# A change to a kernel

A Trainium2 kernel in raw Bass. Each change is traced through the code before it is run; then its result is given, and at the end why.

## The inputs

From the reference program:

~~~python
kernel_name = 'mk_decoder_preln_d1_seqx_r8_82e9e4'
~~~

The reference program's inputs, by name, type and shape:

~~~text
x: float32 [32, 128, 128]
ctx_1024: float32 [32, 128, 128]
L0_attn_W_qk: float32 [128, 1024]
L0_attn_b_qk: float32 [1024]
L0_attn_W_v: float32 [128, 512]
L0_attn_b_v: float32 [512]
L0_attn_W_out: float32 [512, 128]
L0_attn_b_out: float32 [128]
L0_attn_ln_gamma: float32 [128]
L0_attn_ln_beta: float32 [128]
L0_ffn_w1: float32 [512, 128]
L0_ffn_conv_w: float32 [512, 1, 3]
L0_ffn_conv_b: float32 [512]
L0_ffn_w2: float32 [128, 512]
~~~

## The kernel

This version passes the check below. Parts that the changes do not touch are left out, as marked.

~~~python
import concourse.bass as bass
from concourse import mybir
from contextlib import ExitStack
F32 = mybir.dt.float32
F32R = mybir.dt.float32r
BF16 = mybir.dt.bfloat16
ALU = mybir.AluOpType
ACT = mybir.ActivationFunctionType
AX = mybir.AxisListType
def decoder_layer_kernel(nc, x, ctx_in, w_qk, b_qk, w_v, b_v, w_out, b_out, ln_gamma, ln_beta,
                         ffn_w1, conv_w, conv_b, ffn_w2, out):
    B, S, D = x.shape
    P = 128
    HD = w_v.shape[1]
    DH = 64
    NHD = HD // P
    HPH = HD // DH // 2
    CH = ffn_w1.shape[0]
    NC = CH // P
    GB = 4
    NG = B // GB
    N = GB * S
    NHALF = 2 * GB
    BLK = 32
    NBLK = S // BLK
    KR = HPH * NBLK
    DE = DH + 1
    RSQRT2 = 2.0 ** -0.5
    LN_EPS = 1e-5
    DEN_EPS = 1e-8
    LOG_FORGET = -1.1920930376163766e-07
    QMAX = 127.0
    QFLOOR = 1e-5
    ROUND = 1.5 * 2.0 ** 23
    N_WEIGHTS = 9
    POOL_SETUP = 5 + HPH + NBLK
    POOL_IDENT = 2
    SU_DVE_QK, SU_DVE_V, SU_DVE_WABS, SU_DVE_TERN, SU_DVE_ALL = 4, 5, 6, 11, 12
    C_CTX, C_XH2, C_SCORES, C_VALUES, NPC = 1, 2, 3, 4, 5
    Q_XQ, Q_UP, NPQ = 1, (None, 2, None, 3), 3
    D_UP = (1, None, 2, None)
    D_HTR, D_QTR, D_DOWN, NPD = 3, 7, 9, 9
    stack = ExitStack()
    with stack:
        def sb(name, shape, dt=F32):
            return stack.enter_context(nc.sbuf_tensor(name, shape, dt))
        def bank(name):
            return stack.enter_context(nc.psum_tensor(name, [P, 512], F32))
        per = {}
        def sem(name, n=0, at_start=0):
            s = stack.enter_context(nc.semaphore(name))
            per[id(s)] = n, at_start
            return s
# ... lines 54 to 169 left out
        su_dve = sem("su_dve")
        su_act = sem("su_act")
        su_pe = sem("su_pe")
        NPA = 1 + 2 * NHD + GB
# ... lines 174 to 224 left out
        hs_ok = sem("hs_ok", NC)
        am2_ok = sem("am2_ok", GB)
        hq_ok = sem("hq_ok", GB)
        xo_ok = sem("xo_ok", 1)
        stored = sem("stored", 16, 16)
        FIRST_BANKS = (pa, po, pst[1])
        A_QK = {3: 0, 4: 3, 5: 6}, {3: 1, 4: 4, 5: 7}, {3: 2, 4: 5}
        def nth(s, g, n):
            each, at_start = per[id(s)]
            return at_start + each * g + n
        def past(s, g, n):
            value = nth(s, g, n)
            return not isinstance(value, int) or value > 0
        def steps(eng, step, first_a):
            first_a(0)
            step(0, 0, a=True, b=True, c=False, d=False, more=True)
            step(1, 1, a=True, b=True, c=True, d=False, more=True)
            with eng.Fori(0, NG // 2 - 2) as i:
                step(2 + 2 * i, 0, a=True, b=True, c=True, d=True, more=True)
                step(3 + 2 * i, 1, a=True, b=True, c=True, d=True, more=True)
            step(NG - 2, 0, a=True, b=True, c=True, d=True, more=False)
            step(NG - 1, 1, a=False, b=True, c=True, d=True, more=False)
            step(NG, 0, a=False, b=False, c=True, d=True, more=False)
            step(NG + 1, 1, a=False, b=False, c=False, d=True, more=False)
# ... lines 249 to 253 left out
        def _(sp):
            def load_x(g):
                if past(xr_ok, g, 0):
                    sp.wait_ge(xr_ok, nth(xr_ok, g, 0))
                sp.dma_start(xin[:, :, :], x_g[g]).then_inc(x_loaded, 16)
            def load_ctx(g, p):
                if past(pc_filled, g - 1, 0):
                    sp.wait_ge(pc_filled, nth(pc_filled, g - 1, 0))
                sp.dma_start(ctxv[p][:, :, 0:D], ctx_g[g]).then_inc(ctx_loaded[p], 16)
            def store(g):
                sp.wait_ge(xo_ok, nth(xo_ok, g, 1))
                sp.dma_start(out_g[g], xo[:, :, :]).then_inc(stored, 16)
            def step(g, p, a, b, c, d, more):
                if b:
                    load_ctx(g, p)
                if more:
                    load_x(g + 2)
                if d:
                    store(g - 2)
            load_x(0)
            sp.dma_start(wv_raw[:, :], w_v).then_inc(wqkv_in, 16)
            sp.dma_start(wout[:, :, :], w_out.rearrange("(c p) n -> p c n", p=P)).then_inc(w_in, 16)
            sp.dma_start(w1_raw[:, :, :], ffn_w1.rearrange("(c p) d -> p c d", p=P)).then_inc(w_in, 16)
            sp.dma_start(w2_raw[:, :], ffn_w2).then_inc(stored, 16)
            steps(sp, step, lambda g: load_x(g + 1))
            if past(stored, NG, 0):
                sp.wait_ge(stored, nth(stored, NG, 0))
        @block.gpsimd
        def _(pool):
            def link(ins, n):
                ins.then_inc(pool_c, 1)
                pool.wait_ge(pool_c, n)
            nc.gpsimd.memset(half_pow[:, :], -0.5)
            nc.gpsimd.memset(neg_one[:, :], -1.0)
# ... lines 288 to 291 left out
            def power(src, dst):
                return nc.gpsimd.tensor_tensor(dst, src, half_pow[:, :], ALU.pow)
            def stage_a(g, p):
                pool.wait_ge(a_stats, nth(a_stats, g, 1))
                nc.gpsimd.tensor_tensor(a_nm[:, :], a_mv[:, :, 0], neg_one[:, :], ALU.mult)
                nc.gpsimd.tensor_tensor(a_ve[:, :], a_mv[:, :, 1], eps_col[:, :], ALU.add)\
                  .then_inc(a_pool, 1)
                pool.wait_ge(a_pool, nth(a_pool, g, 1))
                if past(xh_ok, g, 0):
                    pool.wait_ge(xh_ok, nth(xh_ok, g, 0))
                power(a_ve[:, :], a_rstd[:, :]).then_inc(a_pool, 1)
                pool.wait_ge(a_pool, nth(a_pool, g, 2))
                nc.gpsimd.tensor_tensor(a_nb[:, :], a_nm[:, :], a_rstd[:, :], ALU.mult).then_inc(a_rstd_ok, 1)
            stage_a(0, 0)
# ... lines 306 to 323 left out
            def carry_wait(n):
                nc.gpsimd.tensor_tensor(pool_pad[:, n:n + 1], half_pow[:, 0:1], half_pow[:, 0:1], ALU.add)
            def stage_a_residual(g, p):
                pool.wait_ge(xh_ok, nth(xh_ok, g, 1))
                carry_wait(GB)
                nc.gpsimd.tensor_scalar(xc[:, :, :], xh[:, :, :], RSQRT2, 1.0, ALU.mult, ALU.mult)\
                  .then_inc(a_pool, 1)
                pool.wait_ge(a_pool, nth(a_pool, g, 3))
                nc.gpsimd.tensor_tensor(xc[:, :, :], xc[:, :, :], xin[:, :, :], ALU.add).then_inc(a_pool, 1)
                pool.wait_ge(a_pool, nth(a_pool, g, 4))
                if past(x1_ok, g - 1, 0):
                    pool.wait_ge(x1_ok, nth(x1_ok, g - 1, 0))
                nc.gpsimd.tensor_tensor(xr[p][:, :, :], xc[:, :, :],
                                        beta_c[:, :].unsqueeze(1).to_broadcast([P, GB, D]), ALU.add)\
                  .then_inc(xr_ok, 1)
            def stage_c_rstd(g, n):
                pool.wait_ge(ln_stats, nth(ln_stats, g, n))
                if n == 1:
                    nc.gpsimd.tensor_tensor(c_nm[:, :], c_mv[:, :, 0], neg_one[:, :], ALU.mult)
                nc.gpsimd.tensor_tensor(c_ve[:, :], c_mv[:, :, 1], eps_col[:, :], ALU.add)\
                  .then_inc(c_pool, 1)
                pool.wait_ge(c_pool, nth(c_pool, g, (1, 4, 5)[n - 1]))
                if n == 1:
                    power(c_ve[:, :], c_rstd[:, :]).then_inc(c_pool, 1)
                    pool.wait_ge(c_pool, nth(c_pool, g, 2))
                    nc.gpsimd.tensor_tensor(c_nb[:, :], c_nm[:, :], c_rstd[:, :], ALU.mult).then_inc(ln_rstd, 1)
                else:
                    power(c_ve[:, :], c_rstd[:, :]).then_inc(ln_rstd, 1)
            def stage_c_residual(g, p):
                pool.wait_ge(yn_ok, nth(yn_ok, g, 1))
                nc.gpsimd.tensor_tensor(yg[:, :, :], yn[:, :, :],
                                        gamma_c[:, :].unsqueeze(1).to_broadcast([P, GB, D]), ALU.mult)\
                  .then_inc(c_pool, 1)
                pool.wait_ge(c_pool, nth(c_pool, g, 3))
                nc.gpsimd.tensor_tensor(x1[:, :, :], yg[:, :, :], xr[p][:, :, :], ALU.add)\
                  .then_inc(x1_ok, 1)
            def stage_c_phi(g, n, dst):
                pool.wait_ge(ph_4_ok, nth(ph_4_ok, g, n))
                nc.gpsimd.tensor_tensor(dst[:, :], ph_4[:, :], ph_u[:, :], ALU.mult).then_inc(phi_ok, 1)
            def stage_d_quant(g, b):
                pool.wait_ge(pd_drained, nth(pd_drained, g, D_HTR + b))
                carry_wait(b)
                nc.gpsimd.tensor_scalar(hq[b][:, :], hr[b % 2][:, :], -ROUND, 1.0, ALU.add, ALU.mult)\
                  .then_inc(hq_ok, 1)
            def step(g, p, a, b, c, d, more):
                if a:
                    stage_a(g + 1, 1 - p)
                if c:
                    stage_c_phi(g - 1, 1, ck)
                    stage_c_rstd(g - 1, 1)
                    stage_c_residual(g - 1, 1 - p)
                if a:
                    stage_a_residual(g + 1, 1 - p)
                if c:
                    stage_c_rstd(g - 1, 2)
                if d:
                    stage_d_quant(g - 2, 0)
                    stage_d_quant(g - 2, 1)
                if c:
                    stage_c_phi(g - 1, 2, cq)
                if d:
                    stage_d_quant(g - 2, 2)
                    stage_d_quant(g - 2, 3)
                if c:
                    stage_c_rstd(g - 1, 3)
            def first_a(g):
                pool.wait_ge(su_dve, SU_DVE_ALL)
                stage_a_residual(g, 0)
            steps(pool, step, first_a)
        @block.scalar
        def _(act):
            act.dma_start(wqk_raw[:, :, :, :], w_qk.rearrange("k (c p w) -> k c p w", p=P, w=2)).then_inc(wqkv_in, 16)
            act.dma_start(bqk[:, :, :], b_qk.rearrange("(c p w) -> p c w", p=P, w=2)).then_inc(w_in, 16)
            act.dma_start(bv[:, :], b_v.rearrange("(c p) -> p c", p=P), allow_slow_non_contiguous=True).then_inc(w_in, 16)
            for r, vec in enumerate((b_out, ln_gamma, ln_beta)):
# ... lines 399 to 401 left out
            def normalise(dst, src, rstd, nb):
                for b in range(GB):
                    last = nc.scalar.activation(dst[:, b, :], src[:, b, :], ACT.Identity, bias=nb[:, b:b + 1],
                                                scale=rstd[:, b:b + 1])
                return last
            def stage_a_norm(g):
                act.wait_ge(a_rstd_ok, nth(a_rstd_ok, g, 1))
                if past(xr_ok, g, 0):
                    act.wait_ge(xr_ok, nth(xr_ok, g, 0))
                if past(pa_filled, g - 1, 1):
                    act.wait_ge(pa_filled, nth(pa_filled, g - 1, 1))
                normalise(xh, xin, a_rstd, a_nb).then_inc(xh_ok, 1)
            def stage_c_out_scale(g):
                act.wait_ge(ln_rstd, nth(ln_rstd, g, 1))
                normalise(yn, yb, c_rstd, c_nb).then_inc(yn_ok, 1)
            def stage_a_hi(g):
                act.wait_ge(pa_filled, nth(pa_filled, g, 1))
                nc.scalar.activation(xt_hi[:, :], pa[:, :], ACT.Copy).then_inc(xt_hi_ok, 1)
            def stage_a_qk(g, p, n, banks=(pa,)):
                c, w = n // 2, n % 2
                act.wait_ge(pa_filled, nth(pa_filled, g, 2 + n))
                nc.scalar.activation((qt, kt)[w][p][:, c, :], banks[n % len(banks)][:, :], ACT.Identity,
                                     bias=bqk[:, c, w:w + 1]).then_inc(pa_drained, 1)
            def stage_a_v(g, p, b, banks=(pa,)):
                act.wait_ge(pa_filled, nth(pa_filled, g, 2 + 2 * NHD + b))
                src = banks[(2 * NHD + b) % len(banks)]
                nc.scalar.activation(v[p][:, b, :, 0:DH], src[:, :].rearrange("p (h d) -> p h d", d=DH),
                                     ACT.Copy).then_inc(pa_drained, 1)
            def stage_b_exp(g, k):
                act.wait_ge(st_shifted, nth(st_shifted, g, k + 1))
                if past(po_filled, g, k - 1):
                    act.wait_ge(po_filled, nth(po_filled, g, k - 1))
                nc.scalar.activation(probs[k % 2][:, :], pst[k % 2][:, :], ACT.Exp,
                                     scale=DH ** -0.5).then_inc(probs_ok, 1)
            def stage_b_ot(g, b):
                act.wait_ge(pot_filled, nth(pot_filled, g, b + 1))
                if past(py_filled, g, b):
                    act.wait_ge(py_filled, nth(py_filled, g, b))
                nc.scalar.activation(ot[:, :, :], pot[:, :].rearrange("p (c s) -> p c s", s=S),
                                     ACT.Copy).then_inc(pot_drained, 1)
            def stage_c_exp(g, n, place):
                act.wait_ge(pc_filled, nth(pc_filled, g, place))
                nc.scalar.activation(ph_r[:, :], pc[:, :], ACT.Relu, scale=-1.0).then_inc(ph_relu, 1)
                act.wait_ge(ph_relu, nth(ph_relu, g, n))
                nc.scalar.activation(ph_e[:, :], ph_r[:, :], ACT.Exp, scale=-1.0).then_inc(ph_exp, 1)
            def stage_c_squares(g, n):
                act.wait_ge(pc_drained, nth(pc_drained, g, (C_CTX, C_XH2)[n - 1]))
                nc.scalar.activation(ph_2[:, :], ph_u[:, :], ACT.Square).then_inc(ph_sq, 1)
                act.wait_ge(ph_sq, nth(ph_sq, g, n))
                if n > 1:
                    act.wait_ge(phi_ok, nth(phi_ok, g, n - 1))
                nc.scalar.activation(ph_4[:, :], ph_2[:, :], ACT.Square).then_inc(ph_4_ok, 1)
            def stage_d_xqt_hi(g):
                act.wait_ge(pq_filled, nth(pq_filled, g, Q_XQ))
                nc.scalar.activation(xqt_hi[:, :], pc[:, :], ACT.Copy).then_inc(xqt_hi_ok, 1)
            def stage_d_conv(g, c):
                if c % 2:
                    act.wait_ge(pq_filled, nth(pq_filled, g, Q_UP[c]))
                else:
                    act.wait_ge(pd_filled, nth(pd_filled, g, D_UP[c]))
                h = (pd, pc)[c % 2]
                nc.scalar.activation(hc[c][:, :, :], h[:, :].rearrange("p (b s) -> p b s", s=S),
                                     ACT.Identity, bias=convb[:, c:c + 1],
                                     scale=convw_m[:, c, 1:2]).then_inc(conv_mid, 1)
            def stage_d_tanh(g, c):
                if c % 2:
                    act.wait_ge(pq_drained, nth(pq_drained, g, Q_UP[c]))
                else:
                    act.wait_ge(pd_drained, nth(pd_drained, g, D_UP[c]))
                if c >= 2:
                    act.wait_ge(hs_ok, nth(hs_ok, g, c - 1))
                nc.scalar.activation(hth[c % 2][:, :, :], hc[c][:, :, :], ACT.Tanh,
                                     scale=0.5).then_inc(tanh_ok, 1)
            def stage_d_round(g, b):
                act.wait_ge(am2_ok, nth(am2_ok, g, b + 1))
                if b >= 2:
                    act.wait_ge(hq_ok, nth(hq_ok, g, b - 1))
                nc.scalar.activation(hr[b % 2][:, :], pd[:, :], ACT.Identity, bias=round_col[:, :],
                                     scale=am2_s[:, b:b + 1]).then_inc(pd_drained, 1)
            def stage_d_hqt(g, pair):
                act.wait_ge(pd_filled, nth(pd_filled, g, D_QTR + pair))
                nc.scalar.activation(hqt[:, 2 * pair:2 * pair + 2, :, :],
                                     pd[:, :].bitcast(BF16).rearrange("p (b c s) -> p b c s", b=2, s=S),
                                     ACT.Copy).then_inc(pd_drained, 1)
            def step(g, p, a, b, c, d, more):
                q = 1 - p
                for k in range(NHALF):
# ... lines 489 to 493 left out
                    if c:
                        if k == 0:
                            stage_c_exp(g - 1, 1, C_CTX)
                        if k == 1:
                            stage_c_squares(g - 1, 1)
                            stage_b_ot(g - 1, GB - 1)
                    if b and k > 1 and k % 2:
                        stage_b_ot(g, k // 2 - 1)
                    if a:
                        if k == 1:
                            stage_a_norm(g + 1)
                        if k == 2:
                            stage_a_hi(g + 1)
                        if k in A_QK[0]:
                            stage_a_qk(g + 1, q, A_QK[0][k])
                        if k >= 6:
                            stage_a_v(g + 1, q, 2 * k - 12)
                    if d:
                        if k == 2:
                            stage_d_conv(g - 2, 0)
                        if k == 3:
                            stage_d_conv(g - 2, 2)
                            stage_d_tanh(g - 2, 1)
                    if c and k == 5:
                        stage_c_exp(g - 1, 2, C_XH2)
                    if b:
                        stage_b_exp(g, k)
                    if a and k in A_QK[1]:
                        stage_a_qk(g + 1, q, A_QK[1][k])
                    if d:
                        if k == 1:
                            stage_d_xqt_hi(g - 2)
                        if k == 2:
                            stage_d_tanh(g - 2, 0)
                            stage_d_conv(g - 2, 1)
                        if k == 3:
                            stage_d_conv(g - 2, 3)
                            if a:
                                stage_a_qk(g + 1, q, A_QK[2][k])
                            stage_d_tanh(g - 2, 2)
                        if k == 4:
                            stage_d_tanh(g - 2, 3)
                        if k == 5:
                            stage_d_round(g - 2, 1)
                        if k == 6:
# ... lines 539 to 541 left out
                            stage_d_hqt(g - 2, 1)
                    if c:
                        if k == 2:
                            stage_c_out_scale(g - 1)
                        if k == 5:
                            stage_c_squares(g - 1, 2)
                    if a:
                        if k in A_QK[2] and not (d and k == 3):
                            stage_a_qk(g + 1, q, A_QK[2][k])
                        if k >= 6:
                            stage_a_v(g + 1, q, 2 * k - 11)
            def first_a(g):
                stage_a_norm(g)
                stage_a_hi(g)
                act.wait_ge(w_in, 16 * N_WEIGHTS)
                for n in range(2 * NHD):
                    stage_a_qk(g, 0, n, FIRST_BANKS)
                act.wait_ge(pool_c, POOL_SETUP)
                nc.scalar.activation(decay_e[:, :], decay[:, :], ACT.Exp, scale=LOG_FORGET).then_inc(su_act, 1)
                for b in range(GB):
                    stage_a_v(g, 0, b, FIRST_BANKS)
            steps(act, step, first_a)
        @block.vector
        def _(dve):
            su = [0]
            def link(ins):
                su[0] += 1
                ins.then_inc(su_dve, 1)
                dve.wait_ge(su_dve, su[0])
            nc.vector.memset(ones_row[:, :], 1.0)
            nc.vector.memset(ones_sq[:, :], 1.0)
# ... lines 573 to 586 left out
            def normalise(dst, src, mv, rstd):
                for b in range(GB):
                    last = nc.vector.tensor_scalar(dst[:, b, :], src[:, b, :], mv[:, b, 0:1], rstd[:, b:b + 1],
                                                   ALU.subtract, ALU.mult)
                return last
            def stage_a_stats(g):
                dve.wait_ge(x_loaded, nth(x_loaded, g, 16))
                if past(xh_ok, g, 0):
                    dve.wait_ge(xh_ok, nth(xh_ok, g, 0))
                norm_stats(xin, a_st, a_mv, a_dve, g, 1).then_inc(a_stats, 1)
            def stage_a_lo(g):
                dve.wait_ge(xt_hi_ok, nth(xt_hi_ok, g, 1))
                nc.vector.tensor_tensor(xt_lo[:, :], pa[:, :], xt_hi[:, :].bitcast(F32), ALU.subtract)\
                  .then_inc(pa_drained, 1)
            def stage_b_max(g, k):
                dve.wait_ge(st_filled, nth(st_filled, g, k + 1))
                if past(pm_filled, g, k):
                    dve.wait_ge(pm_filled, nth(pm_filled, g, k))
                nc.vector.tensor_reduce(rmax[:, :], pst[k % 2][:, :].rearrange("p (n i) -> p n i", i=BLK),
                                        AX.X, ALU.max, apply_transpose=True).then_inc(rmax_ok, 1)
# ... lines 607 to 615 left out
            def stage_b_norm(g, k):
                b, s = k // 2, k % 2
                dve.wait_ge(po_filled, nth(po_filled, g, k + 1))
                o_v = po[:, 0:HPH * DE].rearrange("p (h e) -> p h e", e=DE)
                nc.vector.reciprocal(rden[:, :], o_v[:, :, DH]).then_inc(rden_ok, 1)
                dve.wait_ge(rden_ok, nth(rden_ok, g, k + 1))
                if past(pot_filled, g, b - 1):
                    dve.wait_ge(pot_filled, nth(pot_filled, g, b - 1))
                nc.vector.tensor_tensor(o_sb[b % 2][:, :, s, :], o_v[:, :, 0:DH],
                                        rden[:, :].unsqueeze(2).to_broadcast([P, HPH, DH]), ALU.mult)\
                  .then_inc(po_drained, 1)
            def stage_c_out(g, b):
                if b == 0:
                    if past(yn_ok, g, 0):
                        dve.wait_ge(yn_ok, nth(yn_ok, g, 0))
                dve.wait_ge(py_filled, nth(py_filled, g, b + 1))
                nc.vector.tensor_tensor(yb[:, b, :], pot[:, 0:D], out_bias[:, :], ALU.add)\
                  .then_inc(py_drained, 1)
                dve.wait_ge(py_drained, nth(py_drained, g, b + 1))
                last = nc.vector.bn_stats(y_st[:, b, :], yb[:, b, :])
                if b == GB - 1:
                    last.then_inc(y_stats, 1)
            def stage_c_out_stats(g):
                dve.wait_ge(y_stats, nth(y_stats, g, 1))
                nc.vector.memset(dve_pad[:, :], 0.0)
                for b in range(GB):
                    last = nc.vector.bn_aggr(c_mv[:, b, :], y_st[:, b, :])
                last.then_inc(ln_stats, 1)
            def stage_c_norm2_stats(g):
                dve.wait_ge(x1_ok, nth(x1_ok, g, 1))
                norm_stats(x1, c_st, c_mv, c_dve, g, 1).then_inc(ln_stats, 1)
            def stage_c_norm2(g):
                dve.wait_ge(ln_rstd, nth(ln_rstd, g, 2))
                normalise(xh2, x1, c_mv, c_rstd).then_inc(xh2_ok, 1)
            def stage_c_phi(g, n):
                dve.wait_ge(ph_exp, nth(ph_exp, g, n))
                if past(phi_ok, g, n - 1):
                    dve.wait_ge(phi_ok, nth(phi_ok, g, n - 1))
                nc.vector.scalar_tensor_tensor(ph_u[:, :], pc[:, :], 1.0, ph_e[:, :], ALU.add, ALU.max)\
                  .then_inc(pc_drained, 1)
            def stage_c_decay(g):
                dve.wait_ge(pc_filled, nth(pc_filled, g, C_SCORES))
                nc.vector.tensor_tensor(csc[:, :, :], pc[:, :].rearrange("p (b s) -> p b s", s=S),
                                        decay[:, :].unsqueeze(1).to_broadcast([P, GB, S]), ALU.mult)\
                  .then_inc(pc_drained, 1)
            def stage_c_values(g, p, pair):
                dve.wait_ge(pc_filled, nth(pc_filled, g, C_VALUES + pair))
                o_v = pc[:, 0:2 * (D + 1)].rearrange("p (b e) -> p b e", e=D + 1)
                two = slice(2 * pair, 2 * pair + 2)
                nc.vector.tensor_scalar(cden[:, two], o_v[:, :, D], DEN_EPS, None, ALU.add).then_inc(c_dve, 1)
                dve.wait_ge(c_dve, nth(c_dve, g, 2 + 2 * pair))
                nc.vector.reciprocal(crd[:, two], cden[:, two]).then_inc(c_dve, 1)
                dve.wait_ge(c_dve, nth(c_dve, g, 3 + 2 * pair))
                for j in range(2):
                    b = 2 * pair + j
                    last = nc.vector.scalar_tensor_tensor(x2[p][:, b, :], o_v[:, j, 0:D], crd[:, b:b + 1],
                                                          x1[:, b, :], ALU.mult, ALU.add)
                last.then_inc(pc_drained, 1)
            def stage_c_norm3_stats(g, p):
                dve.wait_ge(pc_drained, nth(pc_drained, g, C_VALUES + 1))
                norm_stats(x2[p], c_st, c_mv, c_dve, g, 6).then_inc(ln_stats, 1)
# ... lines 677 to 687 left out
            def stage_d_quant(g):
                dve.wait_ge(d_dve, nth(d_dve, g, 4))
                for b in range(GB):
                    last = nc.vector.tensor_scalar(xq[:, b, :], xq[:, b, :], am_s[:, b:b + 1], ROUND,
                                                   ALU.mult, ALU.add)
                last.then_inc(d_dve, 1)
                dve.wait_ge(d_dve, nth(d_dve, g, 5))
                for b in range(GB):
                    last = nc.vector.tensor_scalar(xq[:, b, :], xq[:, b, :], ROUND, am_a[:, b:b + 1],
                                                   ALU.subtract, ALU.mult)
                last.then_inc(xq_ok, 1)
            def stage_d_lo(g):
                dve.wait_ge(xqt_hi_ok, nth(xqt_hi_ok, g, 1))
                nc.vector.tensor_tensor(xqt_lo[:, :], pc[:, :], xqt_hi[:, :].bitcast(F32), ALU.subtract)\
                  .then_inc(pq_drained, 1)
            def stage_d_conv(g, c):
                dve.wait_ge(conv_mid, nth(conv_mid, g, c + 1))
                h_v = (pd, pc)[c % 2][:, :].rearrange("p (b s) -> p b s", s=S)
                t = hc[c]
                nc.vector.scalar_tensor_tensor(t[:, :, 1:S], h_v[:, :, 0:S - 1], convw_m[:, c, 0:1],
                                               t[:, :, 1:S], ALU.mult, ALU.add).then_inc(d_conv, 1)
                dve.wait_ge(d_conv, nth(d_conv, g, c + 1))
                nc.vector.scalar_tensor_tensor(t[:, :, 0:S - 1], h_v[:, :, 1:S], convw_m[:, c, 2:3],
                                               t[:, :, 0:S - 1], ALU.mult, ALU.add)\
                  .then_inc(pq_drained if c % 2 else pd_drained, 1)
            def stage_d_silu(g, c):
                dve.wait_ge(tanh_ok, nth(tanh_ok, g, c + 1))
                nc.vector.scalar_tensor_tensor(hs[:, c, :].rearrange("p (b s) -> p b s", s=S),
                                               hth[c % 2][:, :, :], 1.0, hc[c][:, :, :], ALU.add, ALU.mult)\
                  .then_inc(hs_ok, 1)
# ... lines 718 to 737 left out
            def step(g, p, a, b, c, d, more):
                q = 1 - p
                for k in range(NHALF):
# ... lines 741 to 757 left out
                    if c:
# ... lines 759 to 762 left out
                            stage_c_out_stats(g - 1)
                        if k == 7:
                            stage_c_values(g - 1, q, 0)
                    if b and k in (4, 6):
                        stage_c_out(g, k // 2 - 2)
                    if a:
                        if k == 0:
                            stage_a_stats(g + 1)
                    if b and k + 1 < NHALF:
                        stage_b_max(g, k + 1)
                    if a and k + 1 == NHALF:
                        stage_b_max(g + 1, 0)
                    if c:
                        if k == 0:
                            stage_c_phi(g - 1, 1)
                    if a and k == 2:
                        stage_a_lo(g + 1)
                    if d:
                        if k == 2:
                            stage_d_conv(g - 2, 0)
                        if k == 3:
                            stage_d_conv(g - 2, 2)
                            stage_d_silu(g - 2, 1)
# ... lines 786 to 792 left out
                        if k == 5:
                            stage_c_phi(g - 1, 2)
                        if k == 6:
                            stage_c_decay(g - 1)
                        if k == 7:
                            stage_c_values(g - 1, q, 1)
                    if k == 0 and c:
                        stage_b_norm(g - 1, NHALF - 1)
                    if k > 0 and b:
                        stage_b_norm(g, k - 1)
                    if c:
                        if k == 3:
                            stage_c_norm2_stats(g - 1)
# ... lines 806 to 814 left out
            def first_a(g):
                stage_a_stats(g)
                dve.wait_ge(wqkv_in, 32)
                wqk_v = wqk_raw[:, :, :, :].rearrange("k c p w -> k w c p")
                for w in range(2):
                    last = nc.vector.tensor_copy(wqk_hi[:, w, :, :], wqk_v[:, w, :, :])
                link(last)
                stage_a_lo(g)
                link(nc.vector.tensor_copy(wv_hi[:, :], wv_raw[:, :]))
                for w in range(2):
                    last = nc.vector.tensor_tensor(wqk_lo[:, w, :, :], wqk_v[:, w, :, :],
                                                   wqk_hi[:, w, :, :].bitcast(F32), ALU.subtract)
                link(last)
                assert su[0] == SU_DVE_QK
                link(nc.vector.tensor_tensor(wv_lo[:, :], wv_raw[:, :], wv_hi[:, :].bitcast(F32), ALU.subtract))
                assert su[0] == SU_DVE_V
                dve.wait_ge(w_in, 16 * N_WEIGHTS)
                dve.wait_ge(stored, nth(stored, 0, 0))
                nc.vector.tensor_copy(bv_cols[:, :, :], bv[:, :].unsqueeze(2).to_broadcast([P, NHD, P]))
                nc.vector.tensor_reduce(wabs[:, 0:1], w1_raw[:, :, :], AX.XY, ALU.add, apply_absolute_value=True)
                link(nc.vector.tensor_reduce(wabs[:, 1:2], w2_raw[:, :], AX.X, ALU.add, apply_absolute_value=True))
                assert su[0] == SU_DVE_WABS
                dve.wait_ge(pool_c, POOL_SETUP)
                nc.vector.tensor_copy(ident_b[:, :], ident[:, :])
                nc.vector.tensor_copy(head_sel[:, :, :], head_sel_f[:, :, :])
                dve.wait_ge(su_pe, 1)
                nc.vector.tensor_copy(out_bias[:, :], pot[:, 0:D])
                nc.vector.tensor_scalar(gamma_c[:, :], pot[:, D:2 * D], RSQRT2, None, ALU.mult)
                nc.vector.tensor_scalar(beta_c[:, :], pot[:, 2 * D:3 * D], RSQRT2, None, ALU.mult)
                link(nc.vector.tensor_scalar(wmean[:, :], pot[:, 3 * D:3 * D + 2], 1.0 / (CH * D), QFLOOR,
                                             ALU.mult, ALU.max))
                link(nc.vector.reciprocal(wscale[:, :], wmean[:, :]))
                nc.vector.tensor_scalar(convw_m[:, :, :], convw[:, :, :], wmean[:, 0:1], None, ALU.mult)
                nc.vector.tensor_scalar(w1_r[:, :, :], w1_raw[:, :, :], wscale[:, 0:1], ROUND, ALU.mult, ALU.add)
                link(nc.vector.tensor_scalar(w2_r[:, :], w2_raw[:, :], wscale[:, 1:2], ROUND, ALU.mult, ALU.add))
                nc.vector.tensor_scalar(w1_r[:, :, :], w1_r[:, :, :], -ROUND, 1.0, ALU.add, ALU.min)
                link(nc.vector.tensor_scalar(w2_r[:, :], w2_r[:, :], -ROUND, 1.0, ALU.add, ALU.min))
                nc.vector.tensor_scalar(w1_r[:, :, :], w1_r[:, :, :], -1.0, None, ALU.max)
                link(nc.vector.tensor_scalar(w2_r[:, :], w2_r[:, :], -1.0, None, ALU.max))
                assert su[0] == SU_DVE_TERN
                stage_b_max(g, 0)
                dve.wait_ge(su_act, 1)
                nc.vector.tensor_tensor(decay[:, :], decay_e[:, :], tri[:, :], ALU.mult)
                dve.wait_ge(su_pe, 2)
                nc.vector.tensor_copy(w1t[:, :], pc[:, :]).then_inc(pq_drained, 1)
                link(nc.vector.tensor_copy(w2t[:, :, :], pd[:, :].rearrange("p (c n) -> p c n", n=D)))
                assert su[0] == SU_DVE_ALL
            steps(dve, step, first_a)
        @block.tensor
        def _(pe):
            mm = nc.tensor.matmul
            def product(dst, pairs):
                for j, (a, b) in enumerate(pairs):
                    last = mm(dst, a, b, start=(j == 0), stop=(j == len(pairs) - 1))
                return last
            def transposes(dst, srcs, idn):
                for j, src in enumerate(srcs):
                    last = nc.tensor.transpose(dst[:, j * P:(j + 1) * P], src, idn[:, :])
                return last
            def stage_a_transpose(g):
                pe.wait_ge(xh_ok, nth(xh_ok, g, 1))
                if past(pa_drained, g, 0):
                    pe.wait_ge(pa_drained, nth(pa_drained, g, 0))
                transposes(pa, [xh[:, b, :] for b in range(GB)], ident).then_inc(pa_filled, 1)
            def stage_a_qk(g, n, banks=(pa,)):
                c, w = n // 2, n % 2
                pe.wait_ge(pa_drained, nth(pa_drained, g, max(1, 2 + n - len(banks))))
                hi, lo = wqk_hi[:, w, c, :], wqk_lo[:, w, c, :]
                product(banks[n % len(banks)][:, :], [(hi, xt_hi[:, :]), (lo, xt_hi[:, :]), (hi, xt_lo[:, :])]).then_inc(pa_filled, 1)
            def stage_a_v(g, b, banks=(pa,)):
                n = 2 * NHD + b
                pe.wait_ge(pa_drained, nth(pa_drained, g, 2 + n - len(banks)))
                hi, lo = (t[:, b * S:(b + 1) * S] for t in (xt_hi, xt_lo))
                product(banks[n % len(banks)][:, :], [(hi, wv_hi[:, :]), (lo, wv_hi[:, :]), (hi, wv_lo[:, :])]).then_inc(pa_filled, 1)
            def stage_b_scores(g, p, k):
                b, s = k // 2, k % 2
                rows, tok = slice(DH * s, DH * s + DH), slice(b * S, b * S + S)
                if k == 0:
                    pe.wait_ge(pa_drained, nth(pa_drained, g, 1 + 2 * NHD))
                if past(probs_ok, g, k - 1):
                    pe.wait_ge(probs_ok, nth(probs_ok, g, k - 1))
                for h in range(HPH):
                    last = mm(pst[s][:, h * S:(h + 1) * S], kt[p][rows, h, tok], qt[p][rows, h, tok],
                              start=(h == 0), stop=False, skip_group_check=True)
                last.then_inc(st_filled, 1)
            def stage_b_maxima(g, k):
                pe.wait_ge(rmax_ok, nth(rmax_ok, g, k + 1))
                if past(pm_drained, g, k):
                    pe.wait_ge(pm_drained, nth(pm_drained, g, k))
                nc.tensor.transpose(pm[0:KR, 0:P], rmax[:, :], ident[:, :]).then_inc(pm_filled, 1)
            def stage_b_shift(g, k):
                pe.wait_ge(shift_ok, nth(shift_ok, g, k + 1))
                for h in range(HPH):
                    last = mm(pst[k % 2][:, h * S:(h + 1) * S], head_sel[:, h, :],
                              shift[:, :, :].rearrange("r n i -> r (n i)"),
                              start=False, stop=True, skip_group_check=True)
                last.then_inc(st_shifted, 1)
            def stage_b_values(g, p, k):
                b, s = k // 2, k % 2
                if k == 0:
                    pe.wait_ge(pa_drained, nth(pa_drained, g, NPA))
                pe.wait_ge(probs_ok, nth(probs_ok, g, k + 1))
                if past(po_drained, g, k):
                    pe.wait_ge(po_drained, nth(po_drained, g, k))
                for h in range(HPH):
                    last = mm(po[:, h * DE:(h + 1) * DE], probs[s][:, h * S:(h + 1) * S],
                              v[p][:, b, 2 * h + s, :], start=True, stop=True)
                last.then_inc(po_filled, 1)
            def stage_b_transpose(g, b):
                pe.wait_ge(po_drained, nth(po_drained, g, 2 * b + 2))
                if past(py_drained, g, b):
                    pe.wait_ge(py_drained, nth(py_drained, g, b))
                transposes(pot, [o_sb[b % 2][:, c, :, :].rearrange("p s d -> p (s d)") for c in range(NHD)],
                           ident).then_inc(pot_filled, 1)
            def stage_b_project(g, b):
                pe.wait_ge(pot_drained, nth(pot_drained, g, b + 1))
                product(pot[:, 0:D], [(ot[:, c, :], wout[:, c, :]) for c in range(NHD)]).then_inc(py_filled, 1)
            def stage_c_ctx_transpose(g, p):
                pe.wait_ge(ctx_loaded[p], nth(ctx_loaded[p], g, 16))
                if past(pc_drained, g, 0):
                    pe.wait_ge(pc_drained, nth(pc_drained, g, 0))
                transposes(pc, [ctxv[p][:, b, 0:D] for b in range(GB)], ident).then_inc(pc_filled, 1)
            def stage_c_xh2_transpose(g, d):
                pe.wait_ge(xh2_ok, nth(xh2_ok, g, 1))
                pe.wait_ge(pc_drained, nth(pc_drained, g, C_CTX))
                if d:
                    pe.wait_ge(pq_drained, nth(pq_drained, g - 1, NPQ))
                transposes(pc, [xh2[:, b, :] for b in range(GB)], ident).then_inc(pc_filled, 1)
            def stage_c_scores(g):
                pe.wait_ge(phi_ok, nth(phi_ok, g, 2))
                pe.wait_ge(pc_drained, nth(pc_drained, g, C_XH2))
                for b in range(GB):
                    tok = slice(b * S, b * S + S)
                    last = mm(pc[:, tok], ck[:, tok], cq[:, tok], start=True, stop=True)
                last.then_inc(pc_filled, 1)
            def stage_c_values(g, p, pair):
                pe.wait_ge(pc_drained, nth(pc_drained, g, C_SCORES + pair))
                for j in range(2):
                    b = 2 * pair + j
                    last = mm(pc[:, j * (D + 1):(j + 1) * (D + 1)], csc[:, b, :], ctxv[p][:, b, :],
                              start=True, stop=True)
                last.then_inc(pc_filled, 1)
            def stage_d_xq_transpose(g, c):
                pe.wait_ge(xq_ok, nth(xq_ok, g, 1))
                if c:
                    pe.wait_ge(pc_drained, nth(pc_drained, g + 1, C_CTX))
                else:
                    pe.wait_ge(pc_drained, nth(pc_drained, g, NPC))
                transposes(pc, [xq[:, b, :] for b in range(GB)], ident).then_inc(pq_filled, 1)
# ... lines 964 to 974 left out
            def stage_d_hidden_transpose(g, b):
                if b == 0:
                    pe.wait_ge(hs_ok, nth(hs_ok, g, NC))
                pe.wait_ge(pd_drained, nth(pd_drained, g, D_HTR + b - 1))
                transposes(pd, [hs[:, c, b * S:(b + 1) * S] for c in range(NC)], ident).then_inc(pd_filled, 1)
            def stage_d_quant_transpose(g, pair):
                pe.wait_ge(hq_ok, nth(hq_ok, g, 2 * pair + 2))
                pe.wait_ge(pd_drained, nth(pd_drained, g, D_QTR + pair - 1))
                transposes(pd[:, :].bitcast(BF16),
                           [hq[b][:, c * P:(c + 1) * P] for b in (2 * pair, 2 * pair + 1) for c in range(NC)],
                           ident_b).then_inc(pd_filled, 1)
            def stage_d_down(g):
                pe.wait_ge(pd_drained, nth(pd_drained, g, D_DOWN - 1))
                for b in range(GB):
                    for c in range(NC):
                        last = mm(pd[:, b * D:(b + 1) * D], hqt[:, b, c, :], w2t[:, c, :],
                                  start=(c == 0), stop=(c == NC - 1))
                last.then_inc(pd_filled, 1)
            def step(g, p, a, b, c, d, more):
                q = 1 - p
                for k in range(NHALF):
                    if b:
                        stage_b_maxima(g, k)
                        if k + 1 < NHALF:
                            stage_b_scores(g, p, k + 1)
                    if a and k + 1 == NHALF:
                        stage_b_scores(g + 1, q, 0)
                    if a:
                        if k == 2:
                            stage_a_transpose(g + 1)
                        if k in A_QK[0]:
                            stage_a_qk(g + 1, A_QK[0][k])
                        if k >= 6:
                            stage_a_v(g + 1, 2 * k - 12)
                    if k == 1 and c:
                        stage_b_transpose(g - 1, GB - 1)
                    if k > 1 and k % 2 and b:
                        stage_b_transpose(g, k // 2 - 1)
                    if c:
                        if k == 0:
# ... lines 1015 to 1032 left out
                    if b:
                        stage_b_shift(g, k)
                    if k == 0 and c:
                        stage_b_values(g - 1, q, NHALF - 1)
                    if k > 0 and b:
                        stage_b_values(g, p, k - 1)
                    if a and k in A_QK[1]:
                        stage_a_qk(g + 1, A_QK[1][k])
                    if k == 1 and c:
                        stage_b_project(g - 1, GB - 1)
                    if k > 1 and k % 2 and b:
                        stage_b_project(g, k // 2 - 1)
                    if d:
                        if k == 1:
# ... lines 1047 to 1049 left out
                        if k == 3:
                            stage_d_up(g - 2, 3)
                        if k == 5:
                            stage_d_hidden_transpose(g - 2, 2)
                        if k == 7:
                            stage_d_down(g - 2)
                    if a:
                        if k in A_QK[2]:
                            stage_a_qk(g + 1, A_QK[2][k])
                        if k >= 6:
                            stage_a_v(g + 1, 2 * k - 11)
                    if c and k == 6:
                        stage_c_values(g - 1, q, 0)
                    if d:
                        if k == 4:
                            stage_d_hidden_transpose(g - 2, 0)
                        if k == 6:
                            stage_d_quant_transpose(g - 2, 0)
            def first_a(g):
                pe.wait_ge(pool_c, POOL_IDENT)
                stage_a_transpose(g)
                pe.wait_ge(su_dve, SU_DVE_QK)
                for n in range(2 * NHD):
                    stage_a_qk(g, n, FIRST_BANKS)
                pe.wait_ge(su_dve, SU_DVE_WABS)
                for c in range(NHD):
                    mm(pot[:, 0:D], bv_cols[:, c, :], wout[:, c, :], start=(c == 0), stop=False)
                mm(pot[:, 0:D], ones_row[:, :], row_vecs[0:1, 0, :], start=False, stop=True)
                mm(pot[:, D:2 * D], ones_row[:, :], row_vecs[0:1, 1, :], start=True, stop=True)
                mm(pot[:, 2 * D:3 * D], ones_row[:, :], row_vecs[0:1, 2, :], start=True, stop=True)
                mm(pot[:, 3 * D:3 * D + 2], ones_sq[:, :], wabs[:, :], start=True, stop=True).then_inc(su_pe, 1)
                for b in range(GB):
                    stage_a_v(g, b, FIRST_BANKS)
                stage_b_scores(g, 0, 0)
                pe.wait_ge(su_dve, SU_DVE_TERN)
                for c in range(NC):
                    nc.tensor.transpose(pc[:, c * P:(c + 1) * P], w1_r[:, c, :], ident[:, :])
                for c in range(NC):
                    last = nc.tensor.transpose(pd[:, c * P:(c + 1) * P], w2_r[:, c * P:(c + 1) * P], ident[:, :])
                last.then_inc(su_pe, 1)
                pe.wait_ge(pa_drained, nth(pa_drained, g, NPA))
            steps(pe, step, first_a)
_INS = ['x', 'ctx_1024', 'L0_attn_W_qk', 'L0_attn_b_qk', 'L0_attn_W_v', 'L0_attn_b_v', 'L0_attn_W_out',
        'L0_attn_b_out', 'L0_attn_ln_gamma', 'L0_attn_ln_beta', 'L0_ffn_w1', 'L0_ffn_conv_w',
        'L0_ffn_conv_b', 'L0_ffn_w2']
_OUTS = [((32, 128, 128), 'float32')]
def kernel(**inputs):
# ... lines 1097 to 1102 left out
    for name in _INS:
        a = _np.ascontiguousarray(inputs[name])
        arrays[f"in_{name}_dram"] = a
        args.append(nc.dram_tensor(f"in_{name}_dram", a.shape, _mybir.dt.from_np(a.dtype), kind="ExternalInput").ap())
    for i, (shape, dtype) in enumerate(_OUTS):
        dt = _mybir.dt.from_np(_np.dtype(dtype))
        args.append(nc.dram_tensor(f"out_{i}_dram", shape, dt, kind="ExternalOutput").ap())
# ... lines 1110 to 1113 left out
~~~

## The check

Each version is built for the chip and then run in the instruction-level simulator with its race detector on. The run must end, and the outputs must be finite and agree with the reference within bounds. A version can fail by a data race, a semaphore race, a deadlock, NaN or inf, wrong values, a read of memory that it has not written, or a refusal by the build. The simulator fills memory that was never written with NaN and refuses most reads of bytes that still belong to an earlier tile.

## Change 1, to the kernel above

~~~diff
--- before.py
+++ after.py
@@ -35,7 +35,7 @@
     N_WEIGHTS = 9
     POOL_SETUP = 5 + HPH + NBLK
     POOL_IDENT = 2
-    SU_DVE_QK, SU_DVE_V, SU_DVE_WABS, SU_DVE_TERN, SU_DVE_ALL = 4, 5, 6, 11, 12
+    SU_DVE_QK, SU_DVE_V, SU_DVE_WABS, SU_DVE_ROWS, SU_DVE_TERN, SU_DVE_ALL = 4, 5, 6, 7, 11, 12
     C_CTX, C_XH2, C_SCORES, C_VALUES, NPC = 1, 2, 3, 4, 5
     Q_XQ, Q_UP, NPQ = 1, (None, 2, None, 3), 3
     D_UP = (1, None, 2, None)
@@ -228,7 +228,9 @@
         xo_ok = sem("xo_ok", 1)
         stored = sem("stored", 16, 16)
         FIRST_BANKS = (pa, po, pst[1])
-        A_QK = {3: 0, 4: 3, 5: 6}, {3: 1, 4: 4, 5: 7}, {3: 2, 4: 5}
+        def a_product(k, place):
+            n = 2 * k + place - 3
+            return n if 0 <= n < 2 * NHD + GB else None
         def nth(s, g, n):
             each, at_start = per[id(s)]
             return at_start + each * g + n
@@ -366,8 +368,6 @@
                 nc.gpsimd.tensor_scalar(hq[b][:, :], hr[b % 2][:, :], -ROUND, 1.0, ALU.add, ALU.mult)\
                   .then_inc(hq_ok, 1)
             def step(g, p, a, b, c, d, more):
-                if a:
-                    stage_a(g + 1, 1 - p)
                 if c:
                     stage_c_phi(g - 1, 1, ck)
                     stage_c_rstd(g - 1, 1)
@@ -384,11 +384,14 @@
                 if d:
                     stage_d_quant(g - 2, 2)
                     stage_d_quant(g - 2, 3)
+                if more:
+                    stage_a(g + 2, p)
                 if c:
                     stage_c_rstd(g - 1, 3)
             def first_a(g):
-                pool.wait_ge(su_dve, SU_DVE_ALL)
+                pool.wait_ge(su_dve, SU_DVE_ROWS)
                 stage_a_residual(g, 0)
+                stage_a(g + 1, 1)
             steps(pool, step, first_a)
         @block.scalar
         def _(act):
@@ -422,6 +425,11 @@
                 act.wait_ge(pa_filled, nth(pa_filled, g, 2 + n))
                 nc.scalar.activation((qt, kt)[w][p][:, c, :], banks[n % len(banks)][:, :], ACT.Identity,
                                      bias=bqk[:, c, w:w + 1]).then_inc(pa_drained, 1)
+            def stage_a(g, p, n):
+                if n is not None and n < 2 * NHD:
+                    stage_a_qk(g, p, n)
+                elif n is not None:
+                    stage_a_v(g, p, n - 2 * NHD)
             def stage_a_v(g, p, b, banks=(pa,)):
                 act.wait_ge(pa_filled, nth(pa_filled, g, 2 + 2 * NHD + b))
                 src = banks[(2 * NHD + b) % len(banks)]
@@ -500,14 +508,9 @@
                     if b and k > 1 and k % 2:
                         stage_b_ot(g, k // 2 - 1)
                     if a:
-                        if k == 1:
+                        if k == 0:
                             stage_a_norm(g + 1)
-                        if k == 2:
-                            stage_a_hi(g + 1)
-                        if k in A_QK[0]:
-                            stage_a_qk(g + 1, q, A_QK[0][k])
-                        if k >= 6:
-                            stage_a_v(g + 1, q, 2 * k - 12)
+                        stage_a(g + 1, q, a_product(k, 0))
                     if d:
                         if k == 2:
                             stage_d_conv(g - 2, 0)
@@ -518,8 +521,10 @@
                         stage_c_exp(g - 1, 2, C_XH2)
                     if b:
                         stage_b_exp(g, k)
-                    if a and k in A_QK[1]:
-                        stage_a_qk(g + 1, q, A_QK[1][k])
+                    if a:
+                        if k == 0:
+                            stage_a_hi(g + 1)
+                        stage_a(g + 1, q, a_product(k, 1))
                     if d:
                         if k == 1:
                             stage_d_xqt_hi(g - 2)
@@ -528,8 +533,6 @@
                             stage_d_conv(g - 2, 1)
                         if k == 3:
                             stage_d_conv(g - 2, 3)
-                            if a:
-                                stage_a_qk(g + 1, q, A_QK[2][k])
                             stage_d_tanh(g - 2, 2)
                         if k == 4:
                             stage_d_tanh(g - 2, 3)
@@ -545,11 +548,6 @@
                             stage_c_out_scale(g - 1)
                         if k == 5:
                             stage_c_squares(g - 1, 2)
-                    if a:
-                        if k in A_QK[2] and not (d and k == 3):
-                            stage_a_qk(g + 1, q, A_QK[2][k])
-                        if k >= 6:
-                            stage_a_v(g + 1, q, 2 * k - 11)
             def first_a(g):
                 stage_a_norm(g)
                 stage_a_hi(g)
@@ -766,8 +764,8 @@
                     if b and k in (4, 6):
                         stage_c_out(g, k // 2 - 2)
                     if a:
-                        if k == 0:
-                            stage_a_stats(g + 1)
+                        if k == 1:
+                            stage_a_lo(g + 1)
                     if b and k + 1 < NHALF:
                         stage_b_max(g, k + 1)
                     if a and k + 1 == NHALF:
@@ -775,8 +773,6 @@
                     if c:
                         if k == 0:
                             stage_c_phi(g - 1, 1)
-                    if a and k == 2:
-                        stage_a_lo(g + 1)
                     if d:
                         if k == 2:
                             stage_d_conv(g - 2, 0)
@@ -796,6 +792,8 @@
                             stage_c_decay(g - 1)
                         if k == 7:
                             stage_c_values(g - 1, q, 1)
+                    if more and k == 5:
+                        stage_a_stats(g + 2)
                     if k == 0 and c:
                         stage_b_norm(g - 1, NHALF - 1)
                     if k > 0 and b:
@@ -843,6 +841,7 @@
                 nc.vector.tensor_scalar(beta_c[:, :], pot[:, 2 * D:3 * D], RSQRT2, None, ALU.mult)
                 link(nc.vector.tensor_scalar(wmean[:, :], pot[:, 3 * D:3 * D + 2], 1.0 / (CH * D), QFLOOR,
                                              ALU.mult, ALU.max))
+                assert su[0] == SU_DVE_ROWS
                 link(nc.vector.reciprocal(wscale[:, :], wmean[:, :]))
                 nc.vector.tensor_scalar(convw_m[:, :, :], convw[:, :, :], wmean[:, 0:1], None, ALU.mult)
                 nc.vector.tensor_scalar(w1_r[:, :, :], w1_raw[:, :, :], wscale[:, 0:1], ROUND, ALU.mult, ALU.add)
@@ -859,6 +858,7 @@
                 nc.vector.tensor_copy(w1t[:, :], pc[:, :]).then_inc(pq_drained, 1)
                 link(nc.vector.tensor_copy(w2t[:, :, :], pd[:, :].rearrange("p (c n) -> p c n", n=D)))
                 assert su[0] == SU_DVE_ALL
+                stage_a_stats(g + 1)
             steps(dve, step, first_a)
         @block.tensor
         def _(pe):
@@ -881,6 +881,11 @@
                 pe.wait_ge(pa_drained, nth(pa_drained, g, max(1, 2 + n - len(banks))))
                 hi, lo = wqk_hi[:, w, c, :], wqk_lo[:, w, c, :]
                 product(banks[n % len(banks)][:, :], [(hi, xt_hi[:, :]), (lo, xt_hi[:, :]), (hi, xt_lo[:, :])]).then_inc(pa_filled, 1)
+            def stage_a(g, n):
+                if n is not None and n < 2 * NHD:
+                    stage_a_qk(g, n)
+                elif n is not None:
+                    stage_a_v(g, n - 2 * NHD)
             def stage_a_v(g, b, banks=(pa,)):
                 n = 2 * NHD + b
                 pe.wait_ge(pa_drained, nth(pa_drained, g, 2 + n - len(banks)))
@@ -1000,12 +1005,7 @@
                     if a and k + 1 == NHALF:
                         stage_b_scores(g + 1, q, 0)
                     if a:
-                        if k == 2:
-                            stage_a_transpose(g + 1)
-                        if k in A_QK[0]:
-                            stage_a_qk(g + 1, A_QK[0][k])
-                        if k >= 6:
-                            stage_a_v(g + 1, 2 * k - 12)
+                        stage_a(g + 1, a_product(k, 0))
                     if k == 1 and c:
                         stage_b_transpose(g - 1, GB - 1)
                     if k > 1 and k % 2 and b:
@@ -1036,8 +1036,10 @@
                         stage_b_values(g - 1, q, NHALF - 1)
                     if k > 0 and b:
                         stage_b_values(g, p, k - 1)
-                    if a and k in A_QK[1]:
-                        stage_a_qk(g + 1, A_QK[1][k])
+                    if a:
+                        if k == 0:
+                            stage_a_transpose(g + 1)
+                        stage_a(g + 1, a_product(k, 1))
                     if k == 1 and c:
                         stage_b_project(g - 1, GB - 1)
                     if k > 1 and k % 2 and b:
@@ -1053,11 +1055,6 @@
                             stage_d_hidden_transpose(g - 2, 2)
                         if k == 7:
                             stage_d_down(g - 2)
-                    if a:
-                        if k in A_QK[2]:
-                            stage_a_qk(g + 1, A_QK[2][k])
-                        if k >= 6:
-                            stage_a_v(g + 1, 2 * k - 11)
                     if c and k == 6:
                         stage_c_values(g - 1, q, 0)
                     if d:
~~~

### Trace

1. The hunks in order:
   - `SU_DVE_ROWS = 7` is added.
   - `A_QK` becomes `a_product(k, place)`, with `n = 2k + place - 3`.
   - Pool: `stage_a(g + 1)` leaves the head of the step, and `stage_a(g + 2)` runs late under `more`. `first_a` waits for ROWS instead of ALL and also runs `stage_a(1)`. Touched: a_mv, a_nm, a_ve, a_rstd, a_nb, a_pool.
   - ACT: a dispatcher is added, norm and hi move to k=0, and products go two per k. Touched: xh, xt_hi, qt, kt, v, pa_drained.
   - DVE: lo moves to k=1, stats(g+2) to k=5, stats(1) to the end of `first_a`, and an assert is added.
   - PE: a dispatcher is added, the transpose moves to k=0 after the values, and products follow the same formula. Bank pa.

2. Product count. The old table held n = 0..7 plus four V, so NHD = 4, GB = 4 and 12 products are due. k=0 gives -3 and -2, both None. k=1 gives None, 0. k=2 gives 1, 2. k=5 gives 7, 8. k=7 gives 11, then 12, which is None. All of 0..11 appear once, in order, on both ACT and PE. pa_filled gets 1+12 and pa_drained 1+12 = NPA = 13. The counts agree.

3. ROWS = 7. QK is asserted at 4, V at 5 and WABS at 6. The next link is the wmean one, so `assert su[0] == SU_DVE_ROWS` holds. reciprocal makes 8, the three w2_r links 9, 10, 11 = TERN, and the last 12. Pool's residual reads beta_c, and its later stages read gamma_c. Both are written by DVE just before the instruction that carries increment 7. The Trainium skill calls the VectorE queue strict FIFO, and the increment fires on completion of the last of the three. No other pool operand printed comes from increments 8 to 12.

4. Start-up cycle? DVE's stats(1) waits for x_loaded of group 1. SP's `load_x(1)` waits for xr_ok ≥ 1, which is residual(0) on Pool. That needs su_dve 7, already passed by DVE, and xh_ok 1 from ACT's first norm. Pool's `stage_a(1)` then waits for a_stats of group 1. Nothing there needs DVE's step 0, so the chain runs forward. Had Pool still waited for 12, that too would precede stats(1).

5. Steady cycle of stats(g+2) at DVE k=5. x_loaded(g+2) needs xr_ok ≥ g+2, residual(g+1) in Pool's step g. It follows `stage_c_residual(g-1)`, which needs yn_ok from ACT k=2. DVE already waits at k=3 on x1_ok from that same residual, so DVE at k=5 asks only for the next Pool work and a DMA. SP's preceding waits, load_ctx at pc_filled(g-1, 0) and store(g-3), concern work of step g-1 and earlier; stage_d_final's place is left out, but its flag d puts it within that step. No cycle appears.

6. Pool's late `stage_a(g + 2)` sits after quants 2 and 3, which need ACT rounds of the same step. `stage_d_hqt(g - 2, 1)` at ACT k=7 depends on those quants, so they finish by then. The next step's norm(g+2) at ACT k=0 waits for a_rstd_ok, whose producers are all in step g. a_pool order: stage_a(0) 1,2; residual(0) 3,4; stage_a(1) 1,2; residual(1) 3,4; stage_a(2). Each nth value meets its own increment. The last stage_a is NG-1, from step NG-3; residual(NG-1) runs in step NG-2 under `a`. No group is missed or doubled.

7. Reuse of the statistics. stats(g+2) writes a_mv after xh_ok ≥ g+2, so norm(g+1) is done, and it followed a_rstd_ok, after Pool's reads. Power and a_nb overwrite their buffers after the same xh_ok wait. xin is loaded after residual(g+1) read it, and that residual itself waited for norm(g+1). xh is overwritten after `xr_ok` (residual g) and `pa_filled` (transpose g): both waits stay in `stage_a_norm`.

8. The k=0 and k=1 chain. ACT: norm(g+1), exp(g,0), hi. PE: shift(g,0), values(g-1,7), transpose(g+1), waiting for xh_ok and 13(g+1) drains. hi waits for that transpose, and exp(g,0) needs only the earlier shift. DVE k=1: lo waits for hi. PE n=0 at k=1 waits for pa_drained 1, which lo gives. Is there something on DVE before lo that needs PE work after n=0? `stage_b_project(g - 1, GB - 1)` now follows n=0 on PE, so `stage_c_out(g-1, 3)` at DVE k=1 would close a cycle. Its call is in lines 759 to 762, left out. The printed calls at k=4 and 6 for b=0 and 1, with projects at k=3 and 5, suggest k=0 and k=2 for the other two; the printed lines show no cycle.

9. Middle trips. At k=3 PE takes n=3 after ACT's n=2, which is at k=2 after exp(g,2). ACT's `stage_b_ot(g,0)` precedes its n=3, but PE's n=3 does not need ACT n=3, so `stage_b_transpose(g,0)` follows and ot proceeds. PE n=4 waits for ACT n=3, taken before exp(g,3). At k=7 `stage_b_scores(g+1)` needs pa_drained 9, through n=7, drained at ACT k=5. n=11 waits for n=10, drained at k=6. The forward order holds. stage_d_up's place is partly left out; only ups before k=3 matter to ACT's conv 0, and conv 0 precedes n=2 as the old k=2 did hi.

10. Earlier overwrites. v[q] is written from n=8 at k=5. Its last reader, values(g-1,7), is covered by exp(g,1)'s po_filled ≥ 8g wait on ACT. qt/kt[q] at k=1 are last read by scores of g-1, earlier on PE than the product whose pa_filled is awaited; the skill has matmuls complete in program order. xt_hi and xt_lo are rewritten after the transpose of g+1, which follows all products of g. In bank pa, each product waits for the previous drain, and lo for hi, so no two engines meet there.

11. Forecast. No fault follows from the printed lines. The riskiest new access is DVE's early read of xin for g+2, closed by `dve.wait_ge(x_loaded, nth(x_loaded, g, 16))` and SP's xr_ok wait. The residual doubt is the unprinted DVE call order at k=1, where a deadlock would be the failure. A pass is expected.

Verdict before the run: it passes the check (chance of passing: 86 in 100).

### Result

The version passed the check.

## Why change 1 passed

A near version deadlocked:

~~~text
DeadlockException: Deadlock detected!
simulate(): machine quiescent with 44 timeline(s) still parked — deadlock:
  core 0 I-1637: parked on SemWait { wait: SyncWait { sync_type: semaphore, id: 106, ant_name: Some("x_loaded"), wait_mode: sem_ge_imm, wait_value: Some(32), wait_reg: None }, receive_overhead_ns: 11 }
  core 0 I-196: parked on SemWait { wait: SyncWait { sync_type: semaphore, id: 103, ant_name: Some("su_dve"), wait_mode: sem_ge_imm, wait_value: Some(12), wait_reg: None }, receive_overhead_ns: 8 }
[cut]
~~~

From that version to this one:

~~~diff
--- before.py
+++ after.py
@@ -36,5 +36,5 @@
     POOL_SETUP = 5 + HPH + NBLK
     POOL_IDENT = 2
-    SU_DVE_QK, SU_DVE_V, SU_DVE_WABS, SU_DVE_TERN, SU_DVE_ALL = 4, 5, 6, 11, 12
+    SU_DVE_QK, SU_DVE_V, SU_DVE_WABS, SU_DVE_ROWS, SU_DVE_TERN, SU_DVE_ALL = 4, 5, 6, 7, 11, 12
     C_CTX, C_XH2, C_SCORES, C_VALUES, NPC = 1, 2, 3, 4, 5
     Q_XQ, Q_UP, NPQ = 1, (None, 2, None, 3), 3
@@ -390,5 +390,5 @@
                     stage_c_rstd(g - 1, 3)
             def first_a(g):
-                pool.wait_ge(su_dve, SU_DVE_ALL)
+                pool.wait_ge(su_dve, SU_DVE_ROWS)
                 stage_a_residual(g, 0)
                 stage_a(g + 1, 1)
@@ -827,5 +827,4 @@
                 link(nc.vector.tensor_tensor(wv_lo[:, :], wv_raw[:, :], wv_hi[:, :].bitcast(F32), ALU.subtract))
                 assert su[0] == SU_DVE_V
-                stage_a_stats(g + 1)
                 dve.wait_ge(w_in, 16 * N_WEIGHTS)
                 dve.wait_ge(stored, nth(stored, 0, 0))
@@ -843,4 +842,5 @@
                 link(nc.vector.tensor_scalar(wmean[:, :], pot[:, 3 * D:3 * D + 2], 1.0 / (CH * D), QFLOOR,
                                              ALU.mult, ALU.max))
+                assert su[0] == SU_DVE_ROWS
                 link(nc.vector.reciprocal(wscale[:, :], wmean[:, :]))
                 nc.vector.tensor_scalar(convw_m[:, :, :], convw[:, :, :], wmean[:, 0:1], None, ALU.mult)
@@ -859,4 +859,5 @@
                 link(nc.vector.tensor_copy(w2t[:, :, :], pd[:, :].rearrange("p (c n) -> p c n", n=D)))
                 assert su[0] == SU_DVE_ALL
+                stage_a_stats(g + 1)
             steps(dve, step, first_a)
         @block.tensor
~~~

It holds because of where `stage_a_stats(g + 1)` stands in DVE's `first_a`: after `assert su[0] == SU_DVE_ALL`.

That call waits for x_loaded 32, the load of group 1. SP's `load_x` first waits for xr_ok 1. Only `stage_a_residual(0, 0)` on Pool gives it, behind a wait on su_dve. All twelve su_dve links are therefore issued before DVE asks for group 1.

The near version had the call after `assert su[0] == SU_DVE_V`, with su_dve at 5, and Pool waiting for SU_DVE_ALL, 12. DVE waits for SP's load, SP for Pool's residual, and Pool for seven more increments that stand behind DVE's own wait. The two parked waits in the message, x_loaded 32 and su_dve 12, are likely DVE and Pool; the cut output does not name the engines. The rule comes from the code: an in-order queue must not wait on work that needs its later increments.

By that order, lowering Pool's wait to 7 alone would still deadlock, since 5 is less than 7, while moving the call alone breaks this cycle (neither was run). ROWS lets Pool start earlier and is sound: beta_c is written before the link that makes 7.

On a chip. No chip run of this version is shown, and a pass in the simulator leaves that open.

The trace in hindsight. The forecast was right. Step 4 decided it: it traced load, residual and su_dve, the chain that the near run's deadlock shows. Its note that even a wait for 12 would precede stats(1) agrees with the code, but the near run does not test it, since its call stood after link 5.

Step 10 recounts correctly, 8g included. Step 9 is false in "as the old k=2 did hi": before the change `stage_a_hi` stood ahead of `stage_d_conv(g - 2, 0)`. The conclusion is unaffected. Step 8's "exp(g,0) needs only the earlier shift" is also not exact: `stage_b_exp` waits on po_filled for 8g - 1 as well, which is values(g-1, 6), earlier on PE than that shift, so no cycle comes of it.

Step 6's "at ACT k=7" for `stage_d_hqt(g - 2, 1)` rests on left-out lines just above that call. Step 8's places for `stage_c_out` at k=0 and k=2 are a guess, and steps 5 and 9 lean on unprinted d-stage places. The pass settles the deadlock doubt in the simulator, not those exact places.

To carry over. When a prefetch for the next group is moved into an engine's set-up code, follow its load back through buffer release to every set-up count that release needs, and check that the waiting engine has already issued all of those increments.
